# A change to a kernel

A Trainium2 kernel in Tile. Each change is traced through the code before it is run; then its result is given, and at the end why.

## The inputs

From the reference program:

~~~python
kernel_name = 'mk_perceiver_d2_seqx_r4_4dc64f'
~~~

The reference program's inputs, by name, type and shape:

~~~text
x: float32 [16, 64, 256]
ctx_1024: float32 [16, 1601, 256]
L0_xattn_Wq: float32 [256, 256]
L0_xattn_bq: float32 [256]
L0_xattn_Wk: float32 [256, 256]
L0_xattn_bk: float32 [256]
L0_xattn_Wv: float32 [256, 256]
L0_xattn_bv: float32 [256]
L0_attn_in_proj_w: float32 [1024, 256]
L0_attn_in_proj_b: float32 [1024]
L0_attn_conv_w: float32 [512, 1, 4]
L0_attn_conv_b: float32 [512]
L0_attn_x_proj_w: float32 [48, 512]
L0_attn_dt_proj_w: float32 [512, 16]
L0_attn_dt_proj_b: float32 [512]
L0_attn_A_log: float32 [512, 16]
L0_attn_D_param: float32 [512]
L0_attn_out_proj_w: float32 [256, 512]
L0_attn_out_proj_b: float32 [256]
L0_ffn_W_fc: float32 [1024, 256]
L0_ffn_W_proj: float32 [256, 1024]
L1_xattn_Wq: float32 [256, 256]
L1_xattn_bq: float32 [256]
L1_xattn_Wk: float32 [256, 256]
L1_xattn_bk: float32 [256]
L1_xattn_Wv: float32 [256, 256]
L1_xattn_bv: float32 [256]
L1_xattn_Wo: float32 [256, 256]
L1_xattn_bo: float32 [256]
L1_attn_Wq: float32 [256, 256]
L1_attn_bq: float32 [256]
L1_attn_Wk: float32 [256, 256]
L1_attn_bk: float32 [256]
L1_attn_Wv: float32 [256, 256]
L1_attn_bv: float32 [256]
L1_attn_Wo: float32 [256, 256]
L1_attn_bo: float32 [256]
L1_attn_Wtq: float32 [2, 256]
L1_attn_btq: float32 [2]
L1_attn_Wfq: float32 [256, 2]
L1_attn_bfq: float32 [256]
L1_ffn_gate_w: float32 [256, 8]
L1_ffn_gate_b: float32 [8]
L1_ffn_w1: float32 [8, 256, 256]
L1_ffn_b1: float32 [8, 256]
L1_ffn_w2: float32 [8, 256, 256]
L1_ffn_b2: float32 [8, 256]
~~~

## The kernel

This version passes the check below. Parts that the changes do not touch are left out, as marked.

~~~python
import math
from contextlib import ExitStack
import numpy as np
import concourse.bass as bass
import concourse.tile as tile
from concourse import mybir
from concourse.masks import make_identity
from concourse._compat import with_exitstack
F32 = mybir.dt.float32
BF16 = mybir.dt.bfloat16
F32R = mybir.dt.float32r
AF = mybir.ActivationFunctionType
ALU = mybir.AluOpType
AX = mybir.AxisListType
PSUM = bass.MemoryType.PSUM
P = 128
B, L, D = 16, 64, 256
NT = B * L
KC = D // P
NQ = B // 4
LK = 1601
NKB = LK // P
KTAIL = LK - NKB * P
KCHUNKS = ((0, 4), (4, 7), (7, 10), (10, 13))
DIN = 512
NE = DIN // P
DST = 16
DTR = 16
DCONV = 4
DFF = 1024
NF = DFF // P
H, DH = 16, 16
NX = 8
EPS = 1e-5
NEG = -3.0e38
CX_BUFS, CT_BUFS = 9, 8
AFTER = {1: "f0 s0 b0", 3: "f1 s1 b1", 5: "f2 s2 b2", 7: "f3 s3 b3"}
LATER = (1,)
RANKS = {}
LATE = "l2 l3 m0 m1 m2 m3"
SPIKES_AT = (
# ... lines 42 to 54 left out
class Group:
    def __init__(self, xs, q0, nq):
        self.q0, self.tiles = q0, xs[q0 : q0 + nq]
        self.nt = 2 * nq
        self.nb = 2 * self.nt
        self.t = self.nb * L
        self.b0 = 4 * q0
    def x(self, i):
        return self.tiles[i // 2][:, i % 2, :]
    def x2(self, i):
        return self.tiles[i // 2]
@with_exitstack
def kernel_body(ctx: ExitStack, tc: tile.TileContext, a: dict, out: bass.AP):
    nc = tc.nc
    cpool = ctx.enter_context(tc.tile_pool(name="const", bufs=1))
    ln_pool = {}
    stp = ctx.enter_context(tc.tile_pool(name="stat", bufs=4))
    drp = ctx.enter_context(
        tc.tile_pool(name="dram", bufs=2, space=bass.MemoryType.DRAM)
    )
    psm = ctx.enter_context(tc.tile_pool(name="psm", bufs=2, space=PSUM))
    class Lane:
        def __init__(self, name, banks, pool, bufs):
            self.name, self.banks, self.pool, self.bufs = name, banks, pool, bufs
            self.turn = 0
        def mm(self, shape=(P, 512)):
            self.turn = (self.turn + 1) % len(self.banks)
            tag = self.banks[self.turn]
            return psm.tile(
                list(shape), F32, tag=tag, name="mm", bufs=1 if tag in "eg" else 2
            )
        def t2(self, shape=(P, 512), dt=F32):
            return self.pool.tile(
                list(shape), dt, tag="t2" + self.name, name="t2", bufs=self.bufs
            )
        def small(self, shape, tag, dt=F32):
            return stp.tile(list(shape), dt, tag=self.name + tag, name=tag, bufs=2)
    lane = [None]
    def mm(shape=(P, 512)):
        return lane[0].mm(shape)
    def t2(shape=(P, 512)):
        return lane[0].t2(shape)
    def small(shape, tag, dt=F32):
        return lane[0].small(shape, tag, dt)
    def behind(ins, first):
        tc.add_manual_dep(
            ins.ins, first.ins.name,
            mybir.DependencyInfo(
                mybir.DependencyClass.NoSync, mybir.DependencyReason.DATA
            ),
            reason="issue order",
        )
    last_load = [None]
    def dma(out, in_):
        ins = nc.sync.dma_start(out=out, in_=in_)
        if last_load[0] is not None:
            behind(ins, last_load[0])
        last_load[0] = ins
    ident = cpool.tile([P, P], F32, name="ident")
    make_identity(nc, ident)
    identb = cpool.tile([P, P], BF16, name="identb")
    nc.vector.tensor_copy(identb, ident)
    eye64 = cpool.tile([P, L], F32, name="eye64")
    nc.vector.tensor_add(eye64, ident[:, 0:L], ident[:, L:P])
    halves = cpool.tile([P, P], F32, name="halves")
# ... lines 120 to 122 left out
    causal = cpool.tile([P, L], F32, name="causal")
    nc.gpsimd.memset(causal, 1.0)
    for r in range(2):
        nc.gpsimd.affine_select(
            out=causal[r * L : (r + 1) * L, :],
            in_=causal[r * L : (r + 1) * L, :],
            compare_op=ALU.is_ge,
            fill=0.0,
            base=0,
            pattern=[[-1, L]],
            channel_multiplier=1,
        )
    cneg = cpool.tile([P, 8, L], BF16, name="cneg")
    nc.vector.tensor_scalar(
        cneg, causal.unsqueeze(1).to_broadcast([P, 8, L]), -1.0, -NEG, ALU.add, ALU.mult
    )
    hsel = cpool.tile([P, 4], F32, name="hsel")
    nc.vector.tensor_reduce(
        hsel,
        ident.rearrange("p (q s d) -> p s q d", s=4, d=DH // 2),
        AX.XY,
        ALU.add,
    )
    edesc = cpool.tile([P, NX], F32, name="edesc")
    for e in range(NX):
        nc.gpsimd.memset(edesc[:, e : e + 1], float(NX - e))
    halfs = cpool.tile([P, 2], F32, name="halfs")
    nc.gpsimd.memset(halfs[:, 0:1], -0.5)
    nc.gpsimd.memset(halfs[:, 1:2], 0.5)
    lpb = cpool.tile([P, len(LOG1P_ROOTS)], F32, name="lpb")
    for k, (re, _) in enumerate(LOG1P_ROOTS):
        nc.gpsimd.memset(lpb[:, k : k + 1], -LOG1P_K * re)
    xs = [cpool.tile([P, 2, D], F32, name=f"x{q}") for q in range(NQ)]
    def load_x(q):
        dma(out=xs[q], in_=a["x"].rearrange("(q i p) d -> q p i d", q=NQ, p=P)[q])
    def load(pool, name, shape, src):
        t = pool.tile(shape, F32, name=name)
        dma(out=t, in_=src)
        return t
    def load_w(pool, name):
        rows, cols = a[name].shape
        return load(
            pool, name, [P, rows // P, cols], a[name].rearrange("(c p) n -> p c n", p=P)
        )
    def load_parts(pool, name, stage, engine):
        rows, cols = a[name].shape
        shape = [P, rows // P, cols]
        dma(out=stage, in_=a[name].rearrange("(c p) n -> p c n", p=P))
        parts = [pool.tile(shape, F32R, name=f"{name}{k}") for k in range(2)]
        for c in range(shape[1]):
            for o in range(0, cols, 512):
                e = min(o + 512, cols)
                split(stage[:, c, o:e], *(t[:, c, o:e] for t in parts), engine)
        return parts
    def load_row(pool, name):
        n = a[name].shape[0]
        return load(pool, name, [P, n], a[name].partition_broadcast(P))
    turn = [0]
    def evac(dst, src):
        turn[0] = (turn[0] + 1) % 3
        if turn[0] < 2:
            nc.scalar.copy(dst, src)
        else:
            nc.vector.tensor_copy(dst, src)
    def power(out, v, e):
        e = halfs[:, 0:1] if e < 0 else halfs[:, 1:2]
        nc.gpsimd.tensor_tensor(out, v, e.to_broadcast(v.shape), ALU.pow)
    def split(src, hi, lo, engine):
        nc.scalar.copy(hi, src)
        engine.tensor_sub(lo, src, hi.bitcast(F32))
    def ht_tile(g, name):
        k = lane[0].name
        return ln_pool[k].tile(
            [P, KC, g.t], F32, tag=f"hT{k}", name=name, bufs=1 if k == "f" else 2
        )
    def layernorm(g, parts=False):
        h = ln_pool[lane[0].name].tile(
            [P, g.nt, D], F32, tag=f"lnh{lane[0].name}", name="h", bufs=1
        )
        hT = ht_tile(g, "hT")
        if parts:
            hT = [t.bitcast(F32R) for t in (hT, ht_tile(g, "hTlo"))]
        mv = small([P, g.nt, 2], "mv")
        for i in range(g.nt):
            st = small([P, 6], "bst")
            nc.vector.bn_stats(st, g.x(i))
            nc.vector.bn_aggr(mv[:, i, :], st)
        rstd = small([P, g.nt], "rstd")
        nc.gpsimd.tensor_scalar(rstd, mv[:, :, 1], EPS, None, ALU.add)
        power(rstd, rstd, -0.5)
        for i in range(g.nt):
            nc.vector.tensor_scalar(
                h[:, i, :], g.x(i), mv[:, i, 0:1], rstd[:, i : i + 1],
                ALU.subtract, ALU.mult,
            )
        for c0 in range(0, KC, 4 // g.nt):
            nk = 4 // g.nt
            pt = mm()
            for c in range(nk):
                for j in range(g.nt):
                    k = c * g.nt + j
                    nc.tensor.transpose(
                        pt[:, k * P : (k + 1) * P],
                        h[:, j, (c0 + c) * P : (c0 + c + 1) * P],
                        ident,
                    )
            if parts:
                split(
                    pt, *(t[:, c0 : c0 + nk, :].rearrange("p c t -> p (c t)") for t in hT),
                    nc.vector,
                )
            else:
                evac(hT[:, c0 : c0 + nk, :].rearrange("p c t -> p (c t)"), pt)
        return h, hT
    def add_row(g, row):
        for t in g.tiles:
            nc.gpsimd.tensor_add(t, t, rows(row, 2))
    def proj_T(w, src, oc, ps=None, first=None):
        nk = w.shape[1]
        if ps is None:
            ps = mm([P, src.shape[-1]])
        for kc in range(nk):
            ins = nc.tensor.matmul(
                ps, w[:, kc, oc * P : (oc + 1) * P], src[:, kc, :],
                start=(kc == 0), stop=(kc == nk - 1),
            )
            if first is not None:
                behind(ins, first)
        return ps
    def proj_parts(w, src, oc, ps):
        nk = w[0].shape[1]
        for kc in range(nk):
            for n, (u, v) in enumerate(((0, 0), (0, 1), (1, 0))):
                nc.tensor.matmul(
                    ps, w[u][:, kc, oc * P : (oc + 1) * P], src[v][:, kc, :],
                    start=(kc == 0 and n == 0), stop=(kc == nk - 1 and n == 2),
                )
        return ps
    def proj_tok(srcT, w, i):
        nk = w.shape[1]
        ps = mm([P, 2, D])
        for j in range(2):
            for kc in range(nk):
                nc.tensor.matmul(
                    ps[:, j, :],
                    srcT[:, kc, (i + j) * P : (i + j + 1) * P],
# ... lines 269 to 273 left out
    def rows(t, n):
        return t.unsqueeze(1).to_broadcast([P, n, t.shape[-1]])
    blocks = [(j, P if j < NKB else KTAIL) for j in range(NKB + 1)]
    def l0_cross_weights(wp):
        w = {}
        w["wqT"] = load_w(wp, "L0_xattn_WqT")
        w["wkT"] = load_w(wp, "L0_xattn_WkT")
        w["bq"] = load(wp, "L0_xattn_bq", [P, KC], a["L0_xattn_bq"])
        w["bk"] = w["wkT"][:, :, D : D + 1]
        return w
    def l0_cross_prep(wp, w):
        w["qk"] = wp.tile([P, KC, D + 1], F32, name="wqk")
# ... lines 286 to 293 left out
        ps = mm([P, 3])
# ... lines 295 to 305 left out
        w["qkb"] = wp.tile([P, 3], F32, name="qkb")
        nc.vector.tensor_copy(w["qkb"], ps)
    def l0_cross(gs, wp, cp0, cp, wide, then):
        query, w = {}, {}
        def queries(g):
            h, hT = layernorm(g)
            add_row(g, w["bv"])
            qkT = wide.tile([P, KC, g.t], F32, tag="qkT", name="qkT", bufs=2)
            ps = mm([P, KC, g.t])
            for c in range(KC):
                proj_T(w["qk"], hT, c, ps[:, c, :])
                nc.scalar.activation(
                    qkT[:, c, :], ps[:, c, :], AF.Identity, bias=w["qkb"][:, c : c + 1]
                )
            ps = mm([P, g.nt])
            for i in range(g.nt):
                for kc in range(KC):
                    nc.tensor.matmul(
                        ps[:, i : i + 1], hT[:, kc, i * P : (i + 1) * P],
                        w["qk"][:, kc, D : D + 1],
                        start=(kc == 0), stop=(kc == KC - 1),
# ... lines 327 to 333 left out
        def width(q):
            return sum(n for _, n in blocks[slice(*KCHUNKS[q])])
        def load_transposed(k):
            ctr = {}
            for q in range(nch):
                j0, wd = KCHUNKS[q][0], width(q)
                for r in range(2):
                    t = cp.tile([P, KC, 512], F32, tag="cT", name="cT", bufs=CT_BUFS)
# ... lines 342 to 349 left out
        def load_keys(k, cp, bufs, chunks=range(len(KCHUNKS))):
            nat = {}
            for q in chunks:
                j0, j1 = KCHUNKS[q]
                jf = min(j1, NKB)
                for r in range(2):
                    c = cp.tile([P, 4, D], F32, tag="cx", name="cx", bufs=bufs)
# ... lines 357 to 367 left out
        def transposed(nat, q, r):
            j0, j1 = KCHUNKS[q]
            wd = width(q)
            t = cp0.tile([P, KC, 512], F32, tag="cT", name="cT", bufs=6)
            for kc in range(KC):
                pt = psm.tile([P, 512], F32, tag=("ht", "da")[r], name="ct")
# ... lines 374 to 379 left out
                if kc == r:
                    nc.scalar.copy(t[:, kc, :wd], pt[:, :wd])
                else:
                    nc.vector.tensor_copy(t[:, kc, :wd], pt[:, :wd])
            return t
        def scores(k, ctr, nat=None):
            g, i, qkT, qb = query[k]
            pr = wide.tile([P, LK], F32, tag="pr", name="pr", bufs=2)
# ... lines 388 to 415 left out
        def values(k, nat, pr, rs):
            g, i = query[k][:2]
            o_ps = psm.tile([P, D], F32, tag="e", name="o", bufs=1)
            for q in range(nch):
# ... lines 420 to 425 left out
                prT = wide.tile([P, 4, P], F32, tag="prT", name="prT", bufs=2)
# ... lines 427 to 445 left out
            f_ps = mm([P, D])
            for kc in range(KC):
                nc.tensor.matmul(
                    f_ps, oT[:, kc, :], w["wv"][:, kc, :],
                    start=(kc == 0), stop=(kc == KC - 1),
                )
            nc.vector.tensor_add(g.x(i), g.x(i), f_ps)
        last = 2 * NQ - 1
        nat = {0: load_keys(0, cp0, 8, (0,))}
        w |= l0_cross_weights(wp)
        nat[0] |= load_keys(0, cp0, 8, (1, 2, 3))
        l0_cross_prep(wp, w)
        w["wv"] = load_w(wp, "L0_xattn_Wv")
        w["bv"] = load_row(wp, "L0_xattn_bv")
        queries(gs[0])
        ctr = load_transposed(1)
        then(-1)
        ready = scores(0, {}, nat[0])
        for k in range(last + 1):
            coming = None
            if k in LATER:
                values(k, nat.pop(k), *ready)
            if k < last:
                coming = scores(k + 1, ctr)
                if k == 0:
                    nat[k + 1] = load_keys(k + 1, cp, CX_BUFS)
                    then(-2)
                if k + 1 < last:
                    ctr = load_transposed(k + 2)
                if k > 0:
                    nat[k + 1] = load_keys(k + 1, cp, CX_BUFS)
            if k not in LATER:
                values(k, nat.pop(k), *ready)
            if k % 2 == 0 and k < last - 1:
                queries(gs[k // 2 + 1])
            ready = coming
            then(k)
    def l0_ssm_weights(wp):
        n = "L0_attn_"
        w = {}
        w["in_w"] = load_w(wp, n + "in_proj_wT")
        w["in_b"] = load(wp, "in_b", [P, 2 * NE], a[n + "in_proj_b"])
        w["conv_w"] = load(wp, "conv_w", [P, NE, DCONV], a[n + "conv_w"])
        w["conv_b"] = load(wp, "conv_b", [P, NE], a[n + "conv_b"])
        w["xp_w"] = load_w(wp, n + "x_proj_wT")
        w["dt_w"] = load(wp, "dt_w", [DTR, DIN], a[n + "dt_proj_wT"])
        w["dt_b"] = load(wp, "dt_b", [P, NE], a[n + "dt_proj_b"])
        w["A_log"] = load(wp, "A_log", [P, NE, DST], a[n + "A_log"])
        w["D"] = load(wp, "D", [P, NE], a[n + "D_param"])
        w["out_w"] = load_w(wp, n + "out_proj_wT")
        w["out_b"] = load_row(wp, n + "out_proj_b")
        return w
    def l0_ssm_prep(wp, w):
        w["am"] = wp.tile([P, NE, DST], F32, name="am")
        nc.scalar.activation(w["am"], w["A_log"], AF.Exp)
        nc.vector.tensor_scalar(w["am"], w["am"], -1.0, None, ALU.mult)
        for k in ("conv_w", "conv_b"):
            nc.vector.tensor_scalar(w[k], w[k], 0.5, None, ALU.mult)
        cb = wp.tile([P, NE], F32, name="cb")
        nc.vector.tensor_mul(cb, w["conv_w"][:, :, DCONV - 1], w["in_b"][:, :NE])
        nc.vector.tensor_add(w["conv_b"], w["conv_b"], cb)
        w["res_b"] = wp.tile([P, NE], F32, name="res_b")
        nc.vector.tensor_scalar(w["res_b"], w["in_b"][:, NE:], 0.5, None, ALU.mult)
        w["xpad"] = []
        for k in range(2):
            xp = wp.tile([P, 4, L + DCONV - 1], F32, name=f"xpad{k}")
            nc.gpsimd.memset(xp[:, :, 0 : DCONV - 1], 0.0)
            w["xpad"].append(xp)
    def l0_ssm_front(g, w, sp):
        h, hT = layernorm(g)
        add_row(g, w["out_b"])
        st = {"hT": hT}
        u = sp.tile([P, NE, g.t], F32, tag="u", name="u", bufs=2)
        delta = sp.tile([P, NE, g.t], F32, tag="delta", name="delta", bufs=2)
        st |= {"u": u, "delta": delta}
        for c0 in range(0, NE, 2):
            ps = mm([P, 2, g.t])
            cv = t2([P, 2, g.nb, L])
            for k in range(2):
                c = c0 + k
                proj_T(w["in_w"], hT, c, ps[:, k, :])
                xp = w["xpad"][k]
                pk = ps[:, k, :].rearrange("p (b l) -> p b l", l=L)
                nc.scalar.activation(
                    xp[:, :, DCONV - 1 :], pk, AF.Identity, bias=w["in_b"][:, c : c + 1]
                )
                nc.scalar.activation(
                    cv[:, k], pk, AF.Identity, scale=w["conv_w"][:, c, DCONV - 1 :],
                    bias=w["conv_b"][:, c : c + 1],
                )
                for j in range(DCONV - 1):
                    nc.vector.scalar_tensor_tensor(
                        cv[:, k], xp[:, :, j : j + L], w["conv_w"][:, c, j : j + 1],
                        cv[:, k], ALU.mult, ALU.add,
                    )
            cvf = cv.rearrange("p c b l -> p c (b l)")
            th = t2([P, 2, g.t])
            nc.scalar.activation(th, cvf, AF.Tanh)
            nc.vector.scalar_tensor_tensor(
                u[:, c0 : c0 + 2, :], th, 1.0, cvf, ALU.add, ALU.mult
            )
        ps = mm([P, g.t])
        for kc in range(NE):
            nc.tensor.matmul(
                ps[0:96, :], w["xp_w"][:, kc, :], u[:, kc, :],
                start=(kc == 0), stop=(kc == NE - 1),
            )
        dbl = sp.tile([96, g.t], F32, tag="dbl", name="dbl", bufs=2)
        nc.scalar.copy(dbl, ps[0:96, :])
        b_rows = drp.tile([DST, g.t], F32, tag="b_rows", name="b_rows")
        nc.sync.dma_start(out=b_rows, in_=dbl[32 : 32 + DST, :])
        ct_ps = mm([P, g.nt, DST])
        for i in range(g.nt):
            nc.tensor.transpose(
                ct_ps[:, i, :], dbl[64 : 64 + DST, i * P : (i + 1) * P],
                ident[64 : 64 + DST, 64 : 64 + DST],
            )
        ct = sp.tile([P, g.nt, DST], F32, tag="ct", name="ct", bufs=2)
        nc.vector.tensor_copy(ct, ct_ps)
        st |= {"b_rows": b_rows, "ct": ct}
        ud = sp.tile([P, NE, g.t], F32, tag="ud", name="ud", bufs=1)
        st["ud"] = ud
        parts = []
        for c0 in range(0, NE, 2):
            ps = mm([P, 2, g.t])
            rl, e = t2([P, 2, g.t]), t2([P, 2, g.t])
            for k in range(2):
                c = c0 + k
                nc.tensor.matmul(
                    ps[:, k, :], w["dt_w"][:, c * P : (c + 1) * P], dbl[0:DTR, :],
                    start=True, stop=True,
                )
                bias = w["dt_b"][:, c : c + 1]
                nc.scalar.activation(rl[:, k, :], ps[:, k, :], AF.Relu, bias=bias)
                nc.scalar.activation(e[:, k, :], ps[:, k, :], AF.Abs, bias=bias)
            parts.append((c0, rl, e))
        for c0, rl, e in parts:
            nc.scalar.activation(e, e, AF.Exp, scale=-1.0)
            acc = delta[:, c0 : c0 + 2, :]
            for k, (_, im) in enumerate(LOG1P_ROOTS):
                s = sp.tile([P, 2, g.t], F32, tag="sq", name="sq", bufs=2)
                nc.scalar.activation(
                    s, e, AF.Square, scale=LOG1P_K, bias=lpb[:, k : k + 1]
                )
                nc.vector.scalar_tensor_tensor(
                    acc, s, (LOG1P_K * im) ** 2, acc if k else e, ALU.add, ALU.mult
                )
            nc.gpsimd.tensor_add(acc, acc, rl)
            for c in (c0, c0 + 1):
                nc.scalar.activation(
                    ud[:, c, :], u[:, c, :], AF.Identity, scale=w["D"][:, c : c + 1]
                )
            nc.gpsimd.tensor_mul(u[:, c0 : c0 + 2, :], u[:, c0 : c0 + 2, :], acc)
        return st
    def l0_ssm_scan(g, w, sp, st):
        u, delta, ct = st["u"], st["delta"], st["ct"]
        yk = sp.tile([P, g.nt, DIN], F32, tag="yk", name="yk", bufs=1)
        st["yk"] = yk
        da_t = [psm.tile([P, 2, g.nb, L], F32, tag="da", name="da") for _ in range(2)]
        for t in da_t:
            nc.vector.memset(t[:, :, :, 0:1], 0.0)
        for i in range(g.nt):
            pt = psm.tile([P, NE, P], F32, tag="ht", name="ud")
            for c in range(NE):
                nc.tensor.transpose(
                    pt[:, c, :], st["ud"][:, c, i * P : (i + 1) * P], ident
                )
            nc.scalar.copy(yk[:, i, :], pt.rearrange("p c d -> p (c d)"))
        for n in range(DST):
            if n % 2 == 0:
                bn = sp.tile([P, 2, g.t], F32, tag="bn", name="bn", bufs=2)
                nc.sync.dma_start(
                    out=bn, in_=st["b_rows"][n : n + 2].partition_broadcast(P)
                )
            hs = []
            for c0 in range(0, NE, 2):
                da = da_t[c0 // 2]
                for k in range(2):
                    nc.scalar.activation(
                        da[:, k, :, 1:],
                        delta[:, c0 + k, :].rearrange("p (b l) -> p b l", l=L)[:, :, 1:],
                        AF.Exp, scale=w["am"][:, c0 + k, n : n + 1],
                    )
                db = sp.tile([P, 2, g.t], F32, tag="db", name="db", bufs=3)
# ... lines 630 to 633 left out
                hc = sp.tile([P, 2, g.t], F32, tag="hs", name="hs", bufs=4)
# ... lines 635 to 639 left out
            for i in range(g.nt):
                pt = psm.tile([P, NE, P], F32, tag="ht", name="ht")
                for c in range(NE):
                    tr = nc.tensor.transpose(
                        pt[:, c, :], hs[c // 2][:, c % 2, i * P : (i + 1) * P], ident
# ... lines 645 to 651 left out
    def l0_ssm_back(g, w, st):
        u, yk = st["u"], st["yk"]
        for c0 in range(0, NE, 2):
            ps = mm([P, 2, g.t])
            th, gh = t2([P, 2, g.t]), t2([P, 2, g.t])
            for k in range(2):
                c = c0 + k
                proj_T(w["in_w"], st["hT"], NE + c, ps[:, k, :], first=st["late"])
                bias = w["res_b"][:, c : c + 1]
                nc.scalar.activation(th[:, k], ps[:, k], AF.Tanh, scale=0.5, bias=bias)
# ... lines 662 to 674 left out
    def l0_ffn(g, w, gp):
        h, hT = layernorm(g, parts=True)
        f = gp.tile([P, NF, g.t], F32, tag="big" + lane[0].name, name="f")
        nk = 512 // g.t
        for oc in range(0, NF, nk):
            ps = mm([P, nk, g.t])
            for k in range(nk):
                proj_parts(w["fc"], hT, oc + k, ps[:, k, :])
            t = t2([P, nk, g.t])
            nc.scalar.activation(t, ps, AF.Relu)
            nc.gpsimd.tensor_mul(f[:, oc : oc + nk, :], t, t)
        for i in range(0, g.nt, 2):
            ps = proj_tok(f, w["proj"], i)
# ... lines 688 to 694 left out
    def l1_cross_prep(w, wp):
        ps = mm([P, D])
        for c in range(KC):
            nc.tensor.matmul(
                ps, w["bv"][:, c : c + 1].to_broadcast([P, P]), w["wo"][:, c, :],
                start=(c == 0), stop=(c == KC - 1),
            )
        nc.vector.tensor_add(w["bo"], w["bo"], ps)
# ... lines 703 to 718 left out
    def l1_cross_keys(g, w, gp):
# ... lines 720 to 725 left out
        big = gp.tile(
# ... lines 727 to 742 left out
        for b0 in range(0, g.nb, 4):
            ps = mm([P, 4, H // 2, DH])
            for b in range(4):
                tok = slice((b0 + b) * L, (b0 + b + 1) * L)
                for kc in range(KC):
                    for s in range(2):
                        nc.tensor.matmul(
                            ps[s * L : (s + 1) * L, b], cT[:, kc, tok], wv[:, kc, s],
                            start=(kc == 0), stop=(kc == KC - 1),
                        )
# ... lines 753 to 756 left out
    def l1_cross(g, w, gp, kv):
        ke, vb = kv
        h, hT = layernorm(g)
        add_row(g, w["bo"])
        qT = rope(w, "q", hT)
        for i in range(g.nt):
            s_all = []
# ... lines 764 to 782 left out
            for s_ps in s_all:
# ... lines 784 to 793 left out
                pT = gp.tile([P, 4, P], F32, tag="pT" + lane[0].name, name="pT", bufs=2)
# ... lines 795 to 826 left out
    def l1_self_prep(w, wp):
        w["wrep"] = wp.tile([P, KC, 2, L], F32, name="wrep")
        nc.vector.tensor_copy(
            w["wrep"], w["wtq"].unsqueeze(3).to_broadcast([P, KC, 2, L])
        )
        w["f3"] = w["fq"]
        nc.vector.scalar_tensor_tensor(
            w["f3"], w["fq"], 0.1, w["bo3"], ALU.mult, ALU.add
        )
    def l1_self(g, w, gp):
        h, hT = layernorm(g)
        big = gp.tile([P, 9 * g.t], F32, tag="big" + lane[0].name, name="sa")
        used = [0]
        spots = {}
        def gt(shape, name, spot=None):
            n = math.prod(shape[1:])
            if spot is None:
                spots[name] = used[0]
                used[0] += n
            o = spots[spot or name]
            letters = "abcd"[: len(shape) - 1]
            return big[:, o : o + n].rearrange(
                f"p ({' '.join(letters)}) -> p {' '.join(letters)}",
                **dict(zip(letters, shape[1:])),
            )
        qpj = t2([P, 2, g.nt, L])
        for m in range(2):
            ps = mm([P, g.nt * L])
            for kc in range(KC):
                for r in range(2):
                    nc.tensor.matmul(
                        ps[r * L : (r + 1) * L, :],
                        w["wrep"][:, kc, m, :],
                        hT[:, kc, :].rearrange("p (i r k) -> p r i k", r=2, k=L)[:, r],
                        start=(kc == 0), stop=(kc == KC - 1),
                    )
# ... lines 863 to 886 left out
        def batch_sum(src, tag):
            s = small([P, g.nt], tag)
            nc.vector.tensor_reduce(s, src, AX.X, ALU.add)
            ps = mm([P, g.nt])
            nc.tensor.matmul(ps, halves, s, start=True, stop=True)
            return ps
# ... lines 893 to 935 left out
        for c in range(KC):
            nc.scalar.activation(
                qT[:, c, :], proj_T(w["wq"], hT, c), AF.Identity, bias=w["bq"][:, c : c + 1]
            )
            nc.scalar.activation(
                kT[:, c, :], proj_T(w["wk"], hT, c), AF.Identity, bias=w["bk"][:, c : c + 1]
            )
        for i in range(0, g.nt, 2):
            nc.vector.tensor_add(
                v[:, i : i + 2, :], proj_tok(hT, w["wv"], i), rows(w["bv"], 2)
            )
        s_ps = mm(bshp)
        for i in range(g.nt):
            for c in range(KC):
                for r in range(2):
                    tok = slice((2 * i + r) * L, (2 * i + r + 1) * L)
                    nc.tensor.matmul(
                        s_ps[r * L : (r + 1) * L, i, :], qT[:, c, tok], kT[:, c, tok],
                        start=(c == 0), stop=(c == KC - 1),
                    )
# ... lines 956 to 978 left out
        nc.scalar.copy(pbT, pt)
        cxT = gt([P, KC, g.t], "cxT", "qT2")
        nk = 512 // g.t
        for c0 in range(0, KC, nk):
            ps = mm([P, nk, g.t])
            for c in range(nk):
                for i in range(g.nt):
                    nc.tensor.matmul(
                        ps[:, c, i * P : (i + 1) * P],
                        v[:, i, (c0 + c) * P : (c0 + c + 1) * P], pbT[:, i, :],
                        start=True, stop=True,
                    )
            evac(cxT[:, c0 : c0 + nk, :], ps)
        for i in range(0, g.nt, 2):
            nc.gpsimd.tensor_add(g.x2(i), g.x2(i), h[:, i : i + 2, :])
        for i in range(g.nt):
            ps = mm([P, D])
            for c in range(KC):
                nc.tensor.matmul(
                    ps, cxT[:, c, i * P : (i + 1) * P], w["wo"][:, c, :],
                    start=(c == 0), stop=False,
                )
            nc.tensor.matmul(ps, r3T[:, i, :], w["f3"], start=False, stop=True)
            nc.vector.tensor_add(g.x(i), g.x(i), ps)
    def l1_moe(g, w, mp):
        h, hT = layernorm(g, parts=True)
        shp = [P, g.nt, NX]
        g_ps = mm(shp)
        for i in range(g.nt):
            for kc in range(KC):
                for n, (u, v) in enumerate(((0, 0), (0, 1), (1, 0))):
                    nc.tensor.matmul(
                        g_ps[:, i, :], hT[u][:, kc, i * P : (i + 1) * P],
                        w["gate_w"][v][:, kc, :],
                        start=(kc == 0 and n == 0), stop=(kc == KC - 1 and n == 2),
                    )
        s = small(shp, "gs")
        nc.vector.tensor_add(s, g_ps, rows(w["gate_b"], g.nt))
        ed = edesc.unsqueeze(1).to_broadcast(shp)
        def first_best(src, tag):
            m = small([P, g.nt], "m" + tag)
            nc.vector.tensor_reduce(m, src, AX.X, ALU.max)
            oh = small(shp, "oh" + tag)
            nc.vector.tensor_tensor(
                oh, src, m.unsqueeze(2).to_broadcast(shp), ALU.is_equal
            )
            nc.vector.tensor_mul(oh, oh, ed)
            nc.vector.tensor_reduce(m, oh, AX.X, ALU.max)
            nc.vector.tensor_tensor(
                oh, ed, m.unsqueeze(2).to_broadcast(shp), ALU.is_equal
            )
            return oh
        oh1 = first_best(s, "1")
        s2 = small(shp, "s2")
        nc.vector.scalar_tensor_tensor(s2, oh1, NEG, s, ALU.mult, ALU.add)
        oh2 = first_best(s2, "2")
        comb = small(shp, "comb")
        nc.vector.tensor_add(comb, oh1, oh2)
        nc.vector.tensor_mul(comb, comb, s)
        cbT = mp.tile([NX, g.nt, P], F32, tag="cbT", name="cbT", bufs=1)
        pt = mm([P, g.nt, P])
        for j in range(g.nt):
            nc.tensor.transpose(pt[:NX, j, :], comb[:, j, :], ident)
        nc.scalar.copy(cbT, pt[:NX])
        for i in range(0, g.nt, 2):
            ps = mm([P, 2, D])
            for j in range(2):
                nc.tensor.matmul(
                    ps[:, j, :], cbT[:, i + j, :], w["b2"], start=True, stop=True
                )
            nc.vector.tensor_add(g.x2(i), g.x2(i), ps)
        for e in range(NX):
            he = mp.tile([P, KC, g.t], F32, tag="he", name="he", bufs=2)
            hp = [
                mp.tile([P, KC, g.t], F32R, tag=f"he{k}", name="hp", bufs=2)
                for k in range(2)
            ]
            ps = mm([P, KC, g.t])
            for oc in range(KC):
                proj_parts(w["w1"][e], hT, oc, ps[:, oc, :])
                nc.scalar.activation(
                    he[:, oc, :], ps[:, oc, :], AF.Relu,
                    bias=w["b1"][:, e * KC + oc : e * KC + oc + 1],
                )
            split(he, *hp, nc.gpsimd)
            for i in range(0, g.nt, 2):
                ps = mm([P, 2, D])
                for j in range(2):
                    tok = slice((i + j) * P, (i + j + 1) * P)
                    for kc in range(KC):
                        for n, (u, v) in enumerate(((0, 0), (0, 1), (1, 0))):
                            nc.tensor.matmul(
                                ps[:, j, :], hp[u][:, kc, tok], w["w2"][e][v][:, kc, :],
                                start=(kc == 0 and n == 0), stop=(kc == KC - 1 and n == 2),
                            )
                for j in range(2):
                    nc.vector.scalar_tensor_tensor(
                        g.x(i + j), ps[:, j, :], comb[:, i + j, e : e + 1],
                        g.x(i + j), ALU.mult, ALU.add,
                    )
        for k, t in enumerate(g.tiles):
            dma(
                out=out.rearrange("(q i p) d -> q p i d", q=NQ, p=P)[g.q0 + k], in_=t
            )
    def late_weights(gp):
        late = ctx.enter_context(tc.tile_pool(name="late", bufs=1, reuse_waits="tile", side="right"))
        stage = gp.tile([P, KC, DFF], F32, tag="big0", name="stage")
        wf = {
            "fc": load_parts(late, "L0_ffn_W_fcT", stage, nc.gpsimd),
            "proj": load_w(late, "L0_ffn_W_projT"),
        }
        n = "L1_xattn_"
        wc = {k: load_w(late, f"{n}W{k[1:]}T") for k in ("wq", "wk", "wv", "wo")}
        wc |= {k: load(late, n + k, [P, KC], a[n + k]) for k in ("bq", "bk", "bv")}
        wc["bo"] = load_row(late, n + "bo")
        wc |= {k: load(late, k, [P, L], a["rope_" + k]) for k in ("cos", "sin")}
        l1_cross_prep(wc, late)
        n = "L1_attn_"
        wa = {k: load_w(late, f"{n}W{k[1]}T") for k in ("wq", "wk", "wv", "wo")}
        wa |= {k: load(late, n + k, [P, KC], a[n + k]) for k in ("bq", "bk")}
        wa["bv"] = load_row(late, n + "bv")
        wa["wtq"] = load_w(late, n + "WtqT")
        wa["btq"] = load_row(late, n + "btq")
        wa["fq"] = late.tile([3, D], F32, name="fq")
        dma(out=wa["fq"][0:2, :], in_=a[n + "WfqT"])
        dma(out=wa["fq"][2:3, :], in_=a[n + "bfq"])
        wa["bo3"] = gp.tile([P, D], F32, tag="t20", name="bo3", bufs=3)[0:3]
        nc.gpsimd.memset(wa["bo3"], 0.0)
        dma(out=wa["bo3"][2:3, :], in_=a[n + "bo"])
        l1_self_prep(wa, late)
        return wf, wc, wa
    gq = [Group(xs, q, 1) for q in range(NQ)]
    left = ExitStack()
    w0 = left.enter_context(tc.tile_pool(name="w0", bufs=1))
    right = ExitStack()
    wxp = right.enter_context(tc.tile_pool(name="wx", bufs=1, side="right"))
    cp = right.enter_context(tc.tile_pool(name="cx", bufs=1, side="right"))
    wide = right.enter_context(tc.tile_pool(name="wide", bufs=2, side="right"))
    first = ExitStack()
    cp0 = first.enter_context(tc.tile_pool(name="cx0", bufs=1))
    front = Lane("f", ("f",), wide, 2)
    ln_pool["f"] = wide
    lane[0] = front
    load_x(0)
    st = {}
    def rank(step):
        if step in RANKS:
            tc.cur_priority = RANKS[step] * 1000
    late = {}
    def then(k):
        if k == -1:
            for q in range(1, NQ):
                load_x(q)
        elif k == -2:
            late["ws"] = ws = l0_ssm_weights(w0)
            l0_ssm_prep(w0, ws)
        elif k == 1:
            first.close()
            late["sp"] = sp = left.enter_context(tc.tile_pool(name="ssm", bufs=1, reuse_waits="tile"))
            late["before"] = Lane("p", ("g",), sp, 4)
            late["after"] = Lane("a", ("ht",), sp, 2)
            ln_pool["p"] = sp
        if k == 2 * NQ - 1:
            right.close()
            gp = ctx.enter_context(tc.tile_pool(name="grp", bufs=1, reuse_waits="tile", side="right"))
            late["gp"] = gp
            late["w"] = late_weights(gp)
        for step in AFTER.get(k, "").split():
            rank(step)
            q = int(step[1])
            ws, sp = late["ws"], late["sp"]
            if step[0] == "f":
                lane[0] = late["before"]
                st[q] = l0_ssm_front(gq[q], ws, sp)
            elif step[0] == "s":
                l0_ssm_scan(gq[q], ws, sp, st[q])
            else:
                lane[0] = late["after"]
                l0_ssm_back(gq[q], ws, st[q])
        lane[0] = front
    l0_cross(gq, wxp, cp0, cp, wide, then)
    gp = late["gp"]
    wf, wc, wa = late["w"]
    ln_pool["0"] = ln_pool["1"] = gp
    lanes = [Lane("0", ("f",), gp, 3), Lane("1", ("e", "g"), gp, 3)]
    def layers(q):
        lane[0] = lanes[q % 2]
        l0_ffn(gq[q], wf, gp)
        kv = l1_cross_keys(gq[q], wc, gp)
        l1_cross(gq[q], wc, gp, kv)
        l1_self(gq[q], wa, gp)
    for q in range(2):
        rank(f"l{q}")
        layers(q)
    left.close()
    moe = ctx.enter_context(tc.tile_pool(name="moe", bufs=1, reuse_waits="tile"))
    ln_pool["m"] = moe
    n = "L1_ffn_"
    wm = {
        "gate_w": load_parts(
            moe, n + "gate_w", moe.tile([P, KC, NX], F32, name="gate_w"), nc.vector
        ),
        "gate_b": load_row(moe, n + "gate_b"),
        "b1": load(moe, "b1", [P, NX * KC], a[n + "b1"]),
        "b2": load(moe, "b2", [NX, D], a[n + "b2"]),
    }
    w1, w2 = (a[n + k].rearrange("e (c p) n -> p e c n", p=P) for k in ("w1", "w2"))
    for n in ("w1", "w2"):
        wm[n] = [
            [moe.tile([P, KC, D], F32R, name=f"{n}{e}{k}") for k in range(2)]
            for e in range(NX)
        ]
    for e in range(NX):
        for n, w in (("w1", w1), ("w2", w2)):
            stage = moe.tile([P, KC, D], F32, tag="he", name="stage", bufs=2)
            dma(out=stage, in_=w[:, e])
            split(
                *(t.rearrange("p c n -> p (c n)") for t in (stage, *wm[n][e])),
                nc.vector,
            )
    last = Lane("m", ("ht", "da"), moe, 4)
    for step in LATE.split():
        q = int(step[1])
        rank(step)
        if step[0] == "l":
            layers(q)
        else:
            lane[0] = last
            l1_moe(gq[q], wm, moe)
def _columns(v):
    v = v.reshape((v.shape[0] // P, P) + v.shape[1:])
    return v.swapaxes(0, 1)
def _arrange(i):
    ctx = i["ctx_1024"]
    n = {"x": i["x"].reshape(NT, D), "ctx": ctx}
    perm = np.concatenate(
        [np.arange(NKB * P).reshape(P, NKB).T.reshape(-1), np.arange(NKB * P, LK)]
    )
    n["ctxT"] = ctx[:, perm, :].transpose(0, 2, 1)
    n["c64T"] = ctx[:, :L, :].reshape(NT, D).T
    n["L0_xattn_Wv"] = i["L0_xattn_Wv"]
    n["L0_xattn_WqT"] = i["L0_xattn_Wq"].T
    n["L0_xattn_WkT"] = np.concatenate(
        [i["L0_xattn_Wk"].T, i["L0_xattn_bk"].reshape(D, 1)], axis=1
    )
    n["L0_xattn_bv"] = i["L0_xattn_bv"]
    for k in ("L0_xattn_bq", "L0_attn_in_proj_b", "L0_attn_conv_b",
              "L0_attn_dt_proj_b", "L0_attn_A_log", "L0_attn_D_param",
              "L1_attn_bq", "L1_attn_bk", "L1_xattn_bv"):
        n[k] = _columns(i[k])
    n["L0_attn_conv_w"] = _columns(i["L0_attn_conv_w"].reshape(DIN, DCONV))
    for k in ("L0_attn_in_proj_w", "L0_attn_dt_proj_w", "L0_attn_out_proj_w",
              "L0_ffn_W_fc", "L0_ffn_W_proj", "L1_xattn_Wv",
              "L1_xattn_Wo", "L1_attn_Wq", "L1_attn_Wk", "L1_attn_Wv", "L1_attn_Wo",
              "L1_attn_Wtq", "L1_attn_Wfq"):
        n[k + "T"] = i[k].T
    xp = i["L0_attn_x_proj_w"]
    dt, bb, cc = xp[:DTR], xp[DTR : DTR + DST], xp[DTR + DST :]
    n["L0_attn_x_proj_wT"] = np.concatenate([dt, dt, bb, bb, cc, cc], axis=0).T
    half = DH // 2
    perm = np.arange(D).reshape(4, 4, 2, half).transpose(0, 2, 1, 3).reshape(-1)
    for k in ("q", "k"):
        n[f"L1_xattn_W{k}T"] = i["L1_xattn_W" + k].T[:, perm]
        n[f"L1_xattn_b{k}"] = _columns(i["L1_xattn_b" + k][perm])
    for k in ("L0_attn_out_proj_b", "L1_xattn_bo",
              "L1_attn_bv", "L1_attn_btq", "L1_ffn_gate_w", "L1_ffn_gate_b", "L1_ffn_w1",
              "L1_ffn_w2", "L1_ffn_b2"):
        n[k] = i[k]
    for k in ("L1_attn_bfq", "L1_attn_bo"):
        n[k] = i[k].reshape(1, D)
    n["L1_ffn_b1"] = _columns(i["L1_ffn_b1"].reshape(NX * D))
    inv = np.float32(1.0) / np.float32(10000.0) ** (
        np.arange(half, dtype=np.float32) / np.float32(half)
    )
    ang = np.arange(L).astype(np.float32)[None, :] * inv[np.arange(P) % half][:, None]
    sign = np.where(np.arange(P) // (4 * half) % 2 == 0, -1.0, 1.0).astype(np.float32)[:, None]
    cos = np.cos(ang).astype(np.float32)
    sin = np.sin(ang).astype(np.float32) * sign
    n["rope_cos"], n["rope_sin"] = cos, sin
    return {k: np.ascontiguousarray(v) for k, v in n.items()}
def kernel(**inputs):
    import concourse.bacc as bacc
    from concourse.bass_utils import run_bass_kernel_spmd
    given = _arrange({k: np.asarray(v) for k, v in inputs.items()})
    nc = bacc.Bacc("TRN2", target_bir_lowering=False, num_devices=1)
    arrays, aps = {}, {}
    for name, v in given.items():
        arrays[f"in_{name}"] = v
        aps[name] = nc.dram_tensor(
            f"in_{name}", v.shape, mybir.dt.from_np(v.dtype), kind="ExternalInput"
        ).ap()
    out = nc.dram_tensor("out_0", (NT, D), F32, kind="ExternalOutput").ap()
    with tile.TileContext(nc, schedule_with_timeline_sim=True) as tc:
# ... lines 1272 to 1275 left out
~~~

## The check

Each version is built for the chip and then run in the instruction-level simulator with its race detector on. The run must end, and the outputs must be finite and agree with the reference within bounds. A version can fail by a data race, a semaphore race, a deadlock, NaN or inf, wrong values, a read of memory that it has not written, or a refusal by the build. The simulator fills memory that was never written with NaN and refuses most reads of bytes that still belong to an earlier tile. Tile gives a tile its slot at its first write; tiles of one tag take their slots in the order in which the code first writes them, while other ready work may be reordered; a deadlock over slots is found when the kernel is built.

## Change 1, to the kernel above

~~~diff
--- before.py
+++ after.py
@@ -192,8 +192,10 @@
         engine.tensor_sub(lo, src, hi.bitcast(F32))
     def ht_tile(g, name):
         k = lane[0].name
-        return ln_pool[k].tile(
-            [P, KC, g.t], F32, tag=f"hT{k}", name=name, bufs=1 if k == "f" else 2
+        if k == "p":
+            k += str(g.q0 % 2)
+        return ln_pool[k[0]].tile(
+            [P, KC, g.t], F32, tag=f"hT{k}", name=name, bufs=2 if k in "01m" else 1
         )
     def layernorm(g, parts=False):
         h = ln_pool[lane[0].name].tile(
@@ -515,8 +517,9 @@
         h, hT = layernorm(g)
         add_row(g, w["out_b"])
         st = {"hT": hT}
-        u = sp.tile([P, NE, g.t], F32, tag="u", name="u", bufs=2)
-        delta = sp.tile([P, NE, g.t], F32, tag="delta", name="delta", bufs=2)
+        par = g.q0 % 2
+        u = sp.tile([P, NE, g.t], F32, tag=f"u{par}", name="u", bufs=1)
+        delta = sp.tile([P, NE, g.t], F32, tag=f"delta{par}", name="delta", bufs=1)
         st |= {"u": u, "delta": delta}
         for c0 in range(0, NE, 2):
             ps = mm([P, 2, g.t])
@@ -550,7 +553,7 @@
                 ps[0:96, :], w["xp_w"][:, kc, :], u[:, kc, :],
                 start=(kc == 0), stop=(kc == NE - 1),
             )
-        dbl = sp.tile([96, g.t], F32, tag="dbl", name="dbl", bufs=2)
+        dbl = sp.tile([96, g.t], F32, tag=f"dbl{par}", name="dbl", bufs=1)
         nc.scalar.copy(dbl, ps[0:96, :])
         b_rows = drp.tile([DST, g.t], F32, tag="b_rows", name="b_rows")
         nc.sync.dma_start(out=b_rows, in_=dbl[32 : 32 + DST, :])
@@ -1048,14 +1051,10 @@
                 )
             nc.vector.tensor_add(g.x2(i), g.x2(i), ps)
         for e in range(NX):
-            he = mp.tile([P, KC, g.t], F32, tag="he", name="he", bufs=2)
-            hp = [
-                mp.tile([P, KC, g.t], F32R, tag=f"he{k}", name="hp", bufs=2)
-                for k in range(2)
-            ]
+            he, *hp = w["h"][e % 2]
             ps = mm([P, KC, g.t])
             for oc in range(KC):
-                proj_parts(w["w1"][e], hT, oc, ps[:, oc, :])
+                proj_parts(w["experts"][e][0], hT, oc, ps[:, oc, :])
                 nc.scalar.activation(
                     he[:, oc, :], ps[:, oc, :], AF.Relu,
                     bias=w["b1"][:, e * KC + oc : e * KC + oc + 1],
@@ -1068,7 +1067,7 @@
                     for kc in range(KC):
                         for n, (u, v) in enumerate(((0, 0), (0, 1), (1, 0))):
                             nc.tensor.matmul(
-                                ps[:, j, :], hp[u][:, kc, tok], w["w2"][e][v][:, kc, :],
+                                ps[:, j, :], hp[u][:, kc, tok], w["experts"][e][1][v][:, kc, :],
                                 start=(kc == 0 and n == 0), stop=(kc == KC - 1 and n == 2),
                             )
                 for j in range(2):
@@ -1173,6 +1172,10 @@
     left.close()
     moe = ctx.enter_context(tc.tile_pool(name="moe", bufs=1, reuse_waits="tile"))
     ln_pool["m"] = moe
+    experts = {
+        e: [[moe.tile([P, KC, D], F32R, name=f"w{j}{e}{k}") for k in range(2)] for j in range(2)]
+        for e in (6, 7)
+    }
     n = "L1_ffn_"
     wm = {
         "gate_w": load_parts(
@@ -1183,19 +1186,22 @@
         "b2": load(moe, "b2", [NX, D], a[n + "b2"]),
     }
     w1, w2 = (a[n + k].rearrange("e (c p) n -> p e c n", p=P) for k in ("w1", "w2"))
-    for n in ("w1", "w2"):
-        wm[n] = [
-            [moe.tile([P, KC, D], F32R, name=f"{n}{e}{k}") for k in range(2)]
-            for e in range(NX)
-        ]
+    wm["h"] = [
+        [moe.tile([P, KC, 256], t, name=f"he{k}") for t in (F32, F32R, F32R)] for k in range(2)
+    ]
+    experts |= {
+        e: [[moe.tile([P, KC, D], F32R, name=f"w{j}{e}{k}") for k in range(2)] for j in range(2)]
+        for e in range(6)
+    }
     for e in range(NX):
-        for n, w in (("w1", w1), ("w2", w2)):
-            stage = moe.tile([P, KC, D], F32, tag="he", name="stage", bufs=2)
+        for j, w in enumerate((w1, w2)):
+            stage = wm["h"][j][0]
             dma(out=stage, in_=w[:, e])
             split(
-                *(t.rearrange("p c n -> p (c n)") for t in (stage, *wm[n][e])),
+                *(t.rearrange("p c n -> p (c n)") for t in (stage, *experts[e][j])),
                 nc.vector,
             )
+    wm["experts"] = experts
     last = Lane("m", ("ht", "da"), moe, 4)
     for step in LATE.split():
         q = int(step[1])
~~~

### Trace

1. The diff, hunk by hunk.
 - `ht_tile`: for lane "p" the tag `hTp` with two slots becomes `hTp0` and `hTp1` with one slot each. The pool is looked up by `k[0]`, and `bufs` is 2 for lanes 0, 1, m and otherwise 1.
 - `l0_ssm_front`: `u` and `delta` become `u{par}` and `delta{par}`, `bufs=1`, with `par = g.q0 % 2`.
 - `dbl`: tag `dbl{par}`, `bufs=1`.
 - `l1_moe`: the per-expert tiles with tags `he`, `he0`, `he1` are replaced by `he, *hp = w["h"][e % 2]`; `proj_parts` reads `w["experts"][e][0]`.
 - `l1_moe`, second matmul: the weights come from `w["experts"][e][1][v]`.
 - Tail, first part: tiles for experts 6 and 7 are created before the gate weights.
 - Tail, second part: `wm["h"]` is created, two lists of three tiles `[P, KC, 256]`; experts 0 to 5 are created; the loads stage through `wm["h"][j][0]`; `wm["experts"]` is set.

2. `ht_tile`, values by hand. Lane "f": `k = "f"`, tag `hTf`, `"f" in "01m"` is false, one slot as before. Lane "p", q = 0: `k = "p0"`, `k[0] = "p"`, and `ln_pool["p"]` is `sp`. `"p0" in "01m"` is a substring test and false, so one slot. Lanes "0", "1", "m": two slots, which `layernorm(parts=True)` needs for `hT` and `hTlo`. Lane "a" calls no layernorm in the printed lines. Does q = 2 meet a live q = 0 tile? `AFTER` traces f0 s0 b0, f1 s1 b1, f2. The last printed reader of q = 0's `hT` is `proj_T(w["in_w"], st["hT"], NE + c, ...)` in b0, before f2's first write in program order. A two-slot rotation also put q = 2 behind q = 0. The release of q = 0 depends on nothing from q = 2, so this closes.

3. `u`, `delta`, `dbl`. With `Group(xs, q, 1)`, `q0 = q`, so par runs 0, 1, 0, 1. Each front creates one tile of each. `u` is read in the scan and in the back, `delta` in the scan, and `dbl` by the `b_rows` DMA, the transposes and the `dt_w` matmuls. All of q = 0's users are traced before f2. Space: two tags with one slot equal one tag with two. `ud` and `yk` remain single. The left-out lines of the scan and back are unchanged. Nothing new is read unwritten.

4. Weight indexing. `experts[e]` is `[[w0e0, w0e1], [w1e0, w1e1]]`, j selecting w1 or w2. `experts[e][0]` is the high and low pair of w1, as `proj_parts` expects in `w[u][:, kc, ...]` with `w[0].shape[1] = 2`. `experts[e][1][v][:, kc, :]` is w2. The load writes `*experts[e][j]` through `split`, for e = 0, e = 3 and e = 7 alike, before m0. The names `w{j}{e}{k}` run over j in 0..1, e in 0..7 and k in 0..1, so all 32 differ. `wm["experts"]` is set before the `LATE` loop. Right data, written before use.

5. Shapes of the hidden tiles. For one group `nt = 2`, `nb = 4`, `t = 256`, and `[P, KC, 256]` agrees with the former `[P, KC, g.t]`; D = 256 makes the stage fit as well. The types are F32, F32R, F32R. `split` copies on ScalarE and subtracts on GpSimd or VectorE, all in SBUF, so the operands are legal as before.

6. Identity of the hidden tiles. The line is `[moe.tile([P, KC, 256], t, name=f"he{k}") for t in (F32, F32R, F32R)] for k in range(2)`. The variable k is the outer index, and the inner loop varies only t. The names are therefore he0, he0, he0, he1, he1, he1. No `tag=` is given, and the pool has `bufs=1`. Does the name serve as the tag? Tiles without a tag take one from their name. The kernel's helper `load` supports this: `t = pool.tile(shape, F32, name=name)` always assigns to the same variable t, and dozens of weights from it live together in one-slot pools, so the variable cannot be the key. The kernel also makes each simultaneously live untagged tile's name distinct: `x{q}`, `xpad{k}`, `{name}{k}`, `{n}{e}{k}`. The three tiles of one list therefore share one tag and one 2 KiB slot.

7. Loading under that sharing. e = 0, j = 0: `dma(out=stage, ...)` is the first write to `wm["h"][0][0]`, which takes the only slot of tag he0. For j = 1, `wm["h"][1][0]` takes that of he1. For e = 1 to 7 the same two tile objects are rewritten; WAR and RAW dependencies between DMA and `split` order them. Nothing writes members 1 or 2 of either list yet, so the loading can proceed.

8. First expert of m0. `he, *hp = w["h"][0]`. The two ReLU activations write `he`, which already holds the slot. Then `split(he, *hp, nc.gpsimd)` issues `nc.scalar.copy(hi, src)`, with hi = `wm["h"][0][1]`. This is its first write, so it needs the he0 slot, and that belongs to `he`.

9. Can `he` be released before that copy? A release depends on all accessors of the tile. They include this very copy, which reads `src = he`; then the subtract `engine.tensor_sub(lo, src, hi.bitcast(F32))`; then the writes at e = 2, 4, 6 and the same in m1, m2, m3. The copy waits for the slot, the slot waits for the release, and the release waits for the copy. No engine order or DMA timing breaks this cycle. The second member, lo, would wait as well: it needs the slot while hi is an operand of its own instruction. List 1 has the same cycle at e = 1.

10. Why the former version escaped. There `he`, `he0`, `he1` were three tags of two slots each, so source, high and low parts lived in distinct slots, and each tile was created afresh per expert and released after its last use. The new form drops both the distinct tags and the fresh tiles.

11. Space. Before, the hidden tiles took 3 tags × 2 × 2 KiB = 12 KiB. After, at most 6 × 2 KiB if they were distinct, or 4 KiB with the shared tags. The expert weights are 32 × 2 KiB in both. Space does not grow, so a refusal for room is not indicated. The early creation of experts 6 and 7 changes only placement inside the pool.

12. Weighing. The parity tags of hunks 1 to 3 hold and the weight indexing is right. The deciding fact is three tiles live at once under the names he0 and he1 with one slot each; the copy from `he` into its own slot's successor can never be scheduled. This is met while the kernel is being built, ahead of any numeric result. The remaining doubt is whether the default tag really follows the name, which the kernel's own naming supports. The forecast is a slot deadlock.

Verdict before the run: it deadlocks (chance of passing: 7 in 100).

### Result

The version deadlocked.

~~~text
DeadlockException: Deadlock detected!
Tile he0_4881 (needed by I-5990, InstTensorCopy from kernel.py::191) is waiting for a slot of tag 'he0' (without tag= or offset=, a tile's tag is its name) of pool 'moe' (bufs=1); all of that tag's slots are held by he0_4880.
Tile he1_4884 (needed by I-6022, InstTensorCopy from kernel.py::191) is waiting for a slot of tag 'he1' (without tag= or offset=, a tile's tag is its name) of pool 'moe' (bufs=1); all of that tag's slots are held by he1_4883.
Tile mm_6103 (needed by I-6104, InstMatmult from kernel.py::258) is waiting for a slot of tag 'da' of pool 'psm' (bufs=2); all of that tag's slots are held by mm_6039, mm_6071.
Tile h_6554 (needed by I-6567, InstTensorScalarPtr from kernel.py::216) is waiting for a slot of tag 'lnhm' of pool 'moe' (bufs=1); all of that tag's slots are held by h_6232.
If the tiles on a line above must be live at the same time, raise bufs= for their tag or give some of them another tag.
  line 1277, in kernel: with tile.TileContext(nc, schedule_with_timeline_sim=True) as tc:
~~~

## Trying a fix

Steps 6 to 9 found this fault. The ScalarE copy I-5990 needs he0_4881, `hi` of list 0, while its source he0_4880 holds tag 'he0'. I-6022 repeats it with he1_4884 and he1_4883. Each of the six tiles needs its own name.

~~~diff
--- before.py
+++ after.py
@@ -1188,5 +1188,6 @@
     w1, w2 = (a[n + k].rearrange("e (c p) n -> p e c n", p=P) for k in ("w1", "w2"))
     wm["h"] = [
-        [moe.tile([P, KC, 256], t, name=f"he{k}") for t in (F32, F32R, F32R)] for k in range(2)
+        [moe.tile([P, KC, 256], t, name=f"he{k}{m}") for m, t in enumerate((F32, F32R, F32R))]
+        for k in range(2)
     ]
     experts |= {
~~~

Six names, `he00` to `he12`, give six one-slot tags, so source, high and low parts no longer wait for one another, and the waits for 'da' and 'lnhm' behind them should clear. The hidden tiles take 6 × 2 KiB = 12 KiB, as before the change. What remains is the risk of a second fault, in the early placement of experts 6 and 7 or the parity tags. Trace steps 2 to 5 speak against it, so a pass is likely. Chance of passing: 90 in 100.

The patched version passed the check.

The pass confirms that distinct names end the slot cycle and that the waits on 'da' and 'lnhm' go with it; the patched version was not run on a chip. The patch cures the fault for the check, adds no order and gives up nothing of the change. "Each of the six tiles needs its own name" is too strong: separate `tag=` values, or `bufs=3` on each shared name, would also give enough slots. "Trace steps 2 to 5 speak against it" leaves out placement, which is in step 11.

## Why change 1 failed

A tile without `tag=` or `offset=` takes its name as its tag, a rule that the message states itself, and the tiles of one tag share `bufs` slots. A slot cannot pass on before the last use of the tile in it, so a one-slot tag cannot hold both the source and the destination of one instruction when they are two tiles. Before the change, three explicit tags with `bufs=2` kept source, high and low parts apart.

On a chip. The build stops while the instructions are being ordered, so no program exists and nothing reaches a chip.

The trace in hindsight. Step 6 decided it, and steps 8 and 9, which hold, closed the cycle. The doubt left in step 12, whether the name is the tag, is settled by the message.

Steps 2 and 3 leaned in part on left-out lines of the scan and back. The patched version keeps those parity tags and passes, though no run tested them alone. Step 11's counts hold: 3 × 2 × 2 KiB is 12 KiB, and the shared tags come to 4 KiB. The six names bring the total back to 12 KiB.

To carry over. When tagged tiles become untagged ones built in a nested comprehension over a one-slot pool, expand the name for each element, since the name is the tag: tiles that must live together need different names or `tag=` values, or a `bufs=` that gives each of them a slot.
